# Embedding lookup, pairwise dot interaction and three-layer MLP over 512 samples

A Trainium2 kernel in raw Bass, and a series of changes to it. Each change is traced through the code, then its result is given.

Small tables are looked up on PE as one-hot matmuls with the table split into high and low parts, and the other features are gathered by GpSimd and transposed on PE in groups of up to four. Each such move lands in one of two PSUM ring banks, and ACT or DVE copies it into `cols`, from which PE forms the pairwise products ("gram"). DVE picks the pairs into `z`, DMA stores and reloads them as `zt`, and PE, ACT and DVE run three MLP layers for each of four tiles. PE, ACT and DVE all walk the same Python list `steps`, and counting semaphores such as `s_h1`, `s_h2m`, `s_h2`, `s_ym` and `s_y` order every hand-over between them.

## The inputs

The reference program's inputs, by name, type and shape:

~~~text
r_dense_features: float32 [512, 128]
ids: int32 [512, 26]
tbl_0: float32 [1000, 128]
tbl_1: float32 [1000, 128]
tbl_2: float32 [12500, 128]
tbl_3: float32 [125000, 128]
tbl_4: float32 [1000, 128]
tbl_5: float32 [1250, 128]
tbl_6: float32 [12500, 128]
tbl_7: float32 [1000, 128]
tbl_8: float32 [12500, 128]
tbl_9: float32 [12500, 128]
tbl_10: float32 [1250, 128]
tbl_11: float32 [12500, 128]
tbl_12: float32 [1000, 128]
tbl_13: float32 [1250, 128]
tbl_14: float32 [1250, 128]
tbl_15: float32 [1000, 128]
tbl_16: float32 [1000, 128]
tbl_17: float32 [12500, 128]
tbl_18: float32 [12500, 128]
tbl_19: float32 [1250, 128]
tbl_20: float32 [1250, 128]
tbl_21: float32 [12500, 128]
tbl_22: float32 [1250, 128]
tbl_23: float32 [1000, 128]
tbl_24: float32 [1000, 128]
tbl_25: float32 [1250, 128]
W_top1: float32 [479, 512]
b_top1: float32 [512]
W_top2: float32 [512, 256]
b_top2: float32 [256]
W_top3: float32 [256, 1]
~~~

## The kernel

This version passes the check below.

~~~python
import concourse.bass as bass
from concourse import mybir
from contextlib import ExitStack
P = 128
D = 128
TILES = 4
NF = 27
SLOTS = (NF - 1) // 2
NPAIR = NF * SLOTS
ZC = 3
ZP = NPAIR // ZC
H1, H2 = 512, 256
N1, N2 = H1 // P, H2 // P
QUADS = 4
QG = P // QUADS
HALVES = 2
GH = QG // HALVES
TR = 125
ROWS = [1000, 1000, 12500, 125000, 1000, 1250, 12500, 1000, 12500, 12500, 1250, 12500, 1000, 1250,
        1250, 1000, 1000, 12500, 12500, 1250, 1250, 12500, 1250, 1000, 1000, 1250]
N_ONEHOT = 10
ONEHOT = sorted(range(len(ROWS)), key=lambda f: ROWS[f])[:N_ONEHOT]
GATHERED = [f for f in range(len(ROWS)) if f not in ONEHOT]
ORDER = [0] + [1 + f for f in ONEHOT + GATHERED]
GRP = 4
GROUPS = [GATHERED[i:i + GRP] for i in range(0, len(GATHERED), GRP)]
KMAX = max(ROWS[f] for f in ONEHOT) // TR
KH = KMAX // 2
TB = 3
RING = 2
GATHERS_PER_TABLE, GATHERS_AHEAD = 3.3, 4
OHB = 4
C_ID = 0
C_ROW = C_ID + P
C_NEG = C_ROW + 18
C_FAR = C_NEG + 18
C_LAST = C_FAR + SLOTS
C_END = C_LAST + SLOTS
def row_at(k, row, base):
    at = base + (0 if k == 8 else 8) + row
    return slice(at, at + 1)
def partner(k, i):
    if i == k:
        return NF - 1
    return k if k < i <= k + SLOTS else k + SLOTS
def build(nc, dense, ids, ids_rows, tables, consts, w1z, w1d, b1, w2, b2, w3, z_dram, out):
    f32, f32r, i32 = mybir.dt.float32, mybir.dt.float32r, mybir.dt.int32
    ALU, ACT = mybir.AluOpType, mybir.ActivationFunctionType
    groups = [("group", t, g) for t in range(TILES) for g in range(len(GROUPS))]
    steps = [("dense",)]
    for j in range(N_ONEHOT):
        steps.append(("onehot", j))
        while (groups[0][1] * len(GATHERED) + (groups[0][2] + 1) * GRP
               <= GATHERS_AHEAD + GATHERS_PER_TABLE * (j + 1)):
            steps.append(groups.pop(0))
    def take(t, n):
        while n and groups and groups[0][1] <= t:
            steps.append(groups.pop(0))
            n -= 1
    take(0, GRP)
    steps.append(("gram", 0, 0))
    take(1, 1)
    steps.append(("gram", 0, 1))
    take(1, NF)
    steps.append(("gram", 1, 0))
    take(2, 1)
    steps.append(("gram", 1, 1))
    take(2, 1)
    steps.append(("mlp1", 0))
    take(2, 1)
    steps.append(("mlp2", 0))
    take(2, 1)
    steps += [("mlp1", 1), ("mlp3", 0)]
    take(2, NF)
    steps += [("mlp2", 1), ("gram", 2, 0), ("mlp3", 1)]
    take(3, 1)
    steps.append(("gram", 2, 1))
    take(3, NF)
    steps += [("gram", 3, 0), ("gram", 3, 1), ("mlp1", 2), ("mlp2", 2), ("mlp3", 2)]
    steps += [("mlp1", 3), ("mlp2", 3), ("mlp3", 3)]
    moves = [s for s in steps if s[0] in ("dense", "onehot", "group")]
    by_dve = [n for n, s in enumerate(moves) if s[0] == "group" and s[2] % 2 == 0]
    with ExitStack() as ctx:
        def sb(name, shape, dt=f32):
            return ctx.enter_context(nc.sbuf_tensor(name, shape, dt))
        def sem(name):
            return ctx.enter_context(nc.semaphore(name))
        ids_sb = sb("ids_sb", [P, TILES, len(ROWS)], i32)
        const_sb = sb("const_sb", [P, C_END])
        dense_sb = sb("dense_sb", [P, TILES, D])
        dense_t = sb("dense_t", [D, TILES, P])
        emb = sb("emb", [P, TILES, len(GATHERED), D])
        cols = sb("cols", [D, TILES, P, NF])
        ids_row = sb("ids_row", [P, TB, TILES * P], i32)
        table = sb("table", [TR, TB, KMAX, D])
        table_hi = sb("table_hi", [TR, 2, KMAX, D], f32r)
        table_lo = sb("table_lo", [TR, 2, KMAX, D], f32r)
        onehot = sb("onehot", [TR, OHB, KH, TILES * P], f32r)
        distance = sb("distance", [TR, 2, TILES * P])
        z = sb("z", [P, 2, SLOTS, QG])
        zt = sb("zt", [P, 2, ZC, P])
        w1z_sb = sb("w1z_sb", [P, ZC, H1])
        w1d_sb = sb("w1d_sb", [D, H1])
        w2_sb = sb("w2_sb", [P, N1, H2])
        b2_sb = sb("b2_sb", [P, N2])
        w3_sb = sb("w3_sb", [P, N2])
        h1 = sb("h1", [P, N1, P])
        h2 = sb("h2", [P, N2, P])
        y_sb = sb("y_sb", [P, TILES])
        def bank(name):
            return ctx.enter_context(nc.psum_tensor(name, [P, 512], f32))
        ring = [bank(f"ring{i}") for i in range(RING)]
        gram = [bank(f"gram{i}") for i in range(HALVES)]
        h1_ps = [bank(f"h1_ps{i}") for i in range(2)]
        h2_ps = [bank(f"h2_ps{i}") for i in range(N2)]
        ident = const_sb[:, C_ID:C_ID + P]
        s_ids, s_const, s_dense, s_w1, s_w2 = map(sem, ("s_ids", "s_const", "s_dense", "s_w1", "s_w2"))
        s_gather = [[sem(f"s_gather{t}_{g}") for g in range(len(GROUPS))] for t in range(TILES)]
        s_table = [sem(f"s_table{i}") for i in range(TB)]
        s_idrow = [sem(f"s_idrow{i}") for i in range(TB)]
        s_hi, s_lo, s_oh = sem("s_hi"), sem("s_lo"), sem("s_oh")
        s_dist, s_oha = sem("s_dist"), sem("s_oha")
        s_ohused = sem("s_ohused")
        s_full = sem("s_full")
        s_act, s_dve = sem("s_act"), sem("s_dve")
        s_clear = sem("s_clear")
        s_ones = sem("s_ones")
        s_gram = sem("s_gram")
        s_near, s_far, s_z = sem("s_near"), sem("s_far"), sem("s_z")
        s_store = [sem(f"s_store{i}") for i in range(2)]
        s_zt = [sem(f"s_zt{i}") for i in range(2)]
        s_h1m, s_h1 = sem("s_h1m"), sem("s_h1")
        s_h1d = sem("s_h1d")
        s_h2m, s_h2, s_h2d = sem("s_h2m"), sem("s_h2"), sem("s_h2d")
        s_ym, s_y, s_out = sem("s_ym"), sem("s_y"), sem("s_out")
        def empties(n):
            if n in by_dve:
                return s_dve, by_dve.index(n) + 1
            return s_act, n + 1 - len([m for m in by_dve if m < n])
        def filled(n):
            if moves[n][0] == "onehot":
                return s_ohused, 2 * (moves[n][1] + 1)
            return s_full, len([m for m in moves[:n + 1] if m[0] != "onehot"])
        def ktiles(j):
            return ROWS[ONEHOT[j]] // TR
        def column_out(n):
            s = moves[n]
            if s[0] == "group":
                at = 1 + N_ONEHOT + GRP * s[2]
                return cols[:, s[1], :, at:at + len(GROUPS[s[2]])].rearrange("d p f -> d f p")
            return cols[:, :, :, 0 if s[0] == "dense" else 1 + s[1]]
        def column_in(n):
            s = moves[n]
            if s[0] == "group":
                k = len(GROUPS[s[2]])
                return ring[n % RING][:, 0:k * P].rearrange("d (f p) -> d f p", p=P)
            return ring[n % RING][:, :].rearrange("d (t p) -> d t p", p=P)
        def z_rows(t):
            return z_dram[t].rearrange("(k i) (q g) -> q i k g", i=NF, q=QUADS)
        block = ctx.enter_context(nc.Block())
        @block.sync
        def _(sp):
            def load_table(j):
                k = ktiles(j)
                if j >= TB:
                    sp.wait_ge(s_lo, j - TB + 1)
                    sp.wait_ge(s_oh, 2 * (j - TB + 1))
                    sp.wait_ge(s_oha, 2 * (j - TB + 1))
                sp.dma_start(ids_row[:, j % TB, :],
                             ids_rows[ONEHOT[j]:ONEHOT[j] + 1, :].to_broadcast([P, TILES * P])
                             ).then_inc(s_idrow[j % TB], 16)
                rows = tables[ONEHOT[j]].rearrange("(p k) d -> p k d", k=k)
                for a, b in ((0, TR // 16 * 16), (TR // 16 * 16, TR)):
                    sp.dma_start(table[a:b, j % TB, 0:k, :], rows[a:b]).then_inc(s_table[j % TB], 16)
            for j in range(N_ONEHOT // 2):
                load_table(j)
            sp.dma_start(w1z_sb[0:ZP, :, :], w1z).then_inc(s_w1, 16)
            sp.dma_start(w1z_sb[ZP:ZP + 1, 0, :], b1).then_inc(s_w1, 16)
            sp.dma_start(w1d_sb[:], w1d).then_inc(s_w1, 16)
            sp.dma_start(w2_sb[:], w2.rearrange("(k p) n -> p k n", p=P)).then_inc(s_w2, 16)
            sp.dma_start(b2_sb[:], b2).then_inc(s_w2, 16)
            sp.dma_start(w3_sb[:], w3).then_inc(s_w2, 16)
            for j in range(N_ONEHOT // 2, N_ONEHOT):
                load_table(j)
            sp.wait_ge(s_ones, 1)
            for t in range(TILES):
                sp.wait_ge(s_z, HALVES * (t + 1))
                for q in (range(QUADS) if t < TILES - 1 else range(QUADS // 2)):
                    sp.dma_start(z_rows(t)[q], z[32 * q:32 * q + NF, t % 2]).then_inc(s_store[t % 2], 16)
                sp.wait_ge(s_store[t % 2], 16 * QUADS * (t // 2 + 1))
                if t >= 2:
                    sp.wait_ge(s_h1m, 2 * (t - 1))
                sp.dma_start(zt[0:ZP, t % 2], z_dram[t].rearrange("(c p) b -> p c b", p=ZP)
                             ).then_inc(s_zt[t % 2], 16)
            sp.wait_ge(s_y, TILES)
            sp.dma_start(out.rearrange("(p t) o -> p (t o)", t=TILES), y_sb[:]).then_inc(s_out, 16)
            sp.wait_ge(s_out, 16)
        @block.gpsimd
        def _(pool):
            pool.wait_ge(s_ids, 16)
            for t in range(TILES):
                for n, f in enumerate(GATHERED):
                    nc.gpsimd.indirect_dma_start(
                        emb[:, t, n, :], None, tables[f],
                        bass.IndirectOffsetOnAxis(ap=ids_sb[:, t, f:f + 1], axis=0),
                    ).then_inc(s_gather[t][n // GRP], 16)
        @block.tensor
        def _(pe):
            n = 0
            def claim():
                if n >= RING:
                    pe.wait_ge(*empties(n - RING))
            pe.wait_ge(s_const, 16)
            for s in steps:
                if s[0] == "dense":
                    pe.wait_ge(s_dense, 16)
                    for t in range(TILES):
                        last = nc.tensor.transpose(ring[0][:, t * P:(t + 1) * P], dense_sb[:, t, :], ident)
                    last.then_inc(s_full, 1)
                    n += 1
                elif s[0] == "onehot":
                    j, k = s[1], ktiles(s[1])
                    claim()
                    pe.wait_ge(s_hi, j + 1)
                    pe.wait_ge(s_lo, j + 1)
                    for half in range(2):
                        pe.wait_ge(s_oh, 2 * j + half + 1)
                        for c in range(k // 2):
                            if c == k // 2 - 1:
                                pe.wait_ge(s_oha, 2 * j + half + 1)
                            row = half * (k // 2) + c
                            for part in (table_hi, table_lo):
                                last = nc.tensor.matmul(
                                    ring[n % RING][:, :], part[:, j % 2, row, :],
                                    onehot[:, (2 * j + half) % OHB, c, :],
                                    start=(row == 0 and part is table_hi),
                                    stop=(row == k - 1 and part is table_lo))
                        if half == 0:
                            last.then_inc(s_ohused, 1)
                    last.then_inc(s_ohused, 1)
                    n += 1
                elif s[0] == "group":
                    _, t, g = s
                    claim()
                    pe.wait_ge(s_gather[t][g], 16 * len(GROUPS[g]))
                    for i in range(len(GROUPS[g])):
                        last = nc.tensor.transpose(ring[n % RING][:, i * P:(i + 1) * P],
                                                   emb[:, t, GRP * g + i, :], ident)
                    last.then_inc(s_full, 1)
                    n += 1
                elif s[0] == "gram":
                    _, t, half = s
                    if half == 0:
                        at = max(moves.index(("onehot", N_ONEHOT - 1)),
                                 moves.index(("group", t, len(GROUPS) - 1)))
                        for engine in (True, False):
                            pe.wait_ge(*empties(max(m for m in range(at + 1) if (m in by_dve) == engine)))
                    if t == 0:
                        pe.wait_ge(s_clear, 1)
                    else:
                        pe.wait_ge(s_z, HALVES * (t - 1) + half + 1)
                    for g in range(GH):
                        for q in range(QUADS):
                            x = cols[:, t, QG * q + GH * half + g, :]
                            last = nc.tensor.matmul(
                                gram[half][32 * q:32 * q + NF, NF * g:NF * (g + 1)], x, x,
                                start=True, stop=True, tile_position=(0, 32 * q))
                    last.then_inc(s_gram, 1)
                elif s[0] == "mlp1":
                    t = s[1]
                    if t == 0:
                        pe.wait_ge(s_w1, 48)
                        pe.wait_ge(s_w2, 48)
                    if t:
                        pe.wait_ge(s_h1, t)
                        pe.wait_ge(s_h1d, t)
                    for m in range(N1):
                        o = h1_ps[m // 2][:, (m % 2) * P:(m % 2 + 1) * P]
                        nc.tensor.matmul(o, w1d_sb[:, m * P:(m + 1) * P], dense_t[:, t, :],
                                         start=(m % 2 == 0), stop=False, skip_group_check=True)
                    pe.wait_ge(s_zt[t % 2], 16 * (t // 2 + 1))
                    for m in range(N1):
                        o = h1_ps[m // 2][:, (m % 2) * P:(m % 2 + 1) * P]
                        for c in range(ZC):
                            k = ZP + 1 if c == 0 else ZP
                            last = nc.tensor.matmul(o, w1z_sb[0:k, c, m * P:(m + 1) * P],
                                                    zt[0:k, t % 2, c, :], start=False,
                                                    stop=(c == ZC - 1), skip_group_check=True)
                        if m % 2:
                            last.then_inc(s_h1m, 1)
                elif s[0] == "mlp2":
                    t = s[1]
                    for m in range(N2):
                        if m == 0 and t:
                            pe.wait_ge(s_h2, t)
                            pe.wait_ge(s_h2d, t)
                            pe.wait_ge(s_y, t)
                        for c in range(N1):
                            if m == 0 and c == 0:
                                pe.wait_ge(s_h1, t + 1)
                            if m == 0 and c == 2:
                                pe.wait_ge(s_h1d, t + 1)
                            last = nc.tensor.matmul(h2_ps[m][:, 0:P], w2_sb[:, c, m * P:(m + 1) * P],
                                                    h1[:, c, :], start=(c == 0), stop=(c == N1 - 1))
                        last.then_inc(s_h2m, 1)
                else:
                    t = s[1]
                    for m in range(N2):
                        pe.wait_ge(*((s_h2, t + 1) if m == 0 else (s_h2d, t + 1)))
                        last = nc.tensor.matmul(h2_ps[0][:, P:P + 1], h2[:, m, :], w3_sb[:, m:m + 1],
                                                start=(m == 0), stop=(m == N2 - 1))
                    last.then_inc(s_ym, 1)
        @block.scalar
        def _(act):
            act.dma_start(ids_sb[:], ids).then_inc(s_ids, 16)
            act.dma_start(const_sb[:], consts).then_inc(s_const, 16)
            act.dma_start(dense_sb[:], dense.rearrange("(p t) d -> p t d", t=TILES)).then_inc(s_dense, 16)
            def share(j):
                k = ktiles(j)
                act.wait_ge(s_idrow[j % TB], 16 * (j // TB + 1))
                if j:
                    act.wait_ge(s_oha, 2 * j)
                for half in range(2):
                    row = (half + 1) * (k // 2) - 1
                    nc.scalar.activation(distance[:, half, :], ids_row[0:TR, j % TB, :], ACT.Abs,
                                         bias=const_sb[0:TR, row_at(k, row, C_NEG)]).then_inc(s_dist, 1)
                for half in range(2):
                    h = 2 * j + half
                    if h >= OHB:
                        act.wait_ge(s_ohused, h - OHB + 1)
                    act.wait_ge(s_dist, h + 1)
                    nc.scalar.activation(onehot[:, h % OHB, k // 2 - 1, :], distance[:, half, :], ACT.Relu,
                                         bias=1.0, scale=-1.0).then_inc(s_oha, 1)
            def part_hi(j):
                act.wait_ge(s_table[j % TB], 32 * (j // TB + 1))
                if j >= 2:
                    act.wait_ge(s_ohused, 2 * (j - 1))
                nc.scalar.activation(table_hi[:, j % 2, 0:ktiles(j), :], table[:, j % TB, 0:ktiles(j), :],
                                     ACT.Copy).then_inc(s_hi, 1)
            part_hi(0)
            act.wait_ge(s_const, 16)
            share(0)
            n = 0
            for s in steps:
                if s in moves:
                    if s[0] == "dense":
                        act.wait_ge(s_full, n + 1)
                        nc.scalar.activation(dense_t[:], column_in(n), ACT.Copy)
                    if s[0] == "onehot" and s[1] + 1 < N_ONEHOT:
                        part_hi(s[1] + 1)
                        share(s[1] + 1)
                    if n not in by_dve:
                        act.wait_ge(*filled(n))
                        nc.scalar.activation(column_out(n), column_in(n), ACT.Copy).then_inc(s_act, 1)
                    n += 1
                elif s == ("gram", TILES - 1, HALVES - 1):
                    act.wait_ge(s_z, HALVES * TILES)
                    for q in range(QUADS // 2, QUADS):
                        act.dma_start(z_rows(s[1])[q], z[32 * q:32 * q + NF, s[1] % 2]).then_inc(s_store[s[1] % 2], 16)
                elif s[0] == "mlp1":
                    t = s[1]
                    act.wait_ge(s_h1m, 2 * t + 1)
                    if t:
                        act.wait_ge(s_h2m, N2 * t)
                    nc.scalar.activation(h1[:, 0:2, :], h1_ps[0][:, 0:2 * P].rearrange("p (m b) -> p m b", b=P),
                                         ACT.Relu).then_inc(s_h1, 1)
                elif s[0] == "mlp2":
                    t = s[1]
                    act.wait_ge(s_h2m, N2 * t + 1)
                    if t:
                        act.wait_ge(s_ym, t)
                    nc.scalar.activation(h2[:, 0, :], h2_ps[0][:, 0:P], ACT.Relu,
                                         bias=b2_sb[:, 0:1]).then_inc(s_h2, 1)
        @block.vector
        def _(dve):
            for half in range(HALVES):
                last = nc.vector.memset(gram[half][:, :], 0.0)
            last.then_inc(s_clear, 1)
            nc.vector.memset(zt[96:P, :, :, :], 1.0).then_inc(s_ones, 1)
            dve.wait_ge(s_const, 16)
            def prepare(j):
                k = ktiles(j)
                dve.wait_ge(s_table[j % TB], 32 * (j // TB + 1))
                dve.wait_ge(s_hi, j + 1)
                if j >= 2:
                    dve.wait_ge(s_ohused, 2 * (j - 1))
                nc.vector.tensor_tensor(table_lo[:, j % 2, 0:k, :], table[:, j % TB, 0:k, :],
                                        table_hi[:, j % 2, 0:k, :].bitcast(f32),
                                        ALU.subtract).then_inc(s_lo, 1)
                dve.wait_ge(s_idrow[j % TB], 16 * (j // TB + 1))
                for half in range(2):
                    h = 2 * j + half
                    if h >= OHB:
                        dve.wait_ge(s_ohused, h - OHB + 1)
                    for c in range(k // 2 - 1):
                        row = half * (k // 2) + c
                        last = nc.vector.tensor_scalar(
                            onehot[:, h % OHB, c, :], ids_row[0:TR, j % TB, :],
                            const_sb[0:TR, row_at(k, row, C_ROW)], None, ALU.is_equal)
                    last.then_inc(s_oh, 1)
            prepare(0)
            n = 0
            for s in steps:
                if s[0] == "onehot" and s[1] + 1 < N_ONEHOT:
                    prepare(s[1] + 1)
                if s in moves:
                    if n in by_dve:
                        dve.wait_ge(*filled(n))
                        nc.vector.tensor_copy(column_out(n), column_in(n)).then_inc(s_dve, 1)
                    n += 1
                elif s[0] == "gram":
                    _, t, half = s
                    if t >= 2:
                        dve.wait_ge(s_store[t % 2], 16 * QUADS * (t // 2))
                    dve.wait_ge(s_gram, HALVES * t + half + 1)
                    g = gram[half][:, 0:GH * NF].rearrange("p (g j) -> p j g", j=NF)
                    o = z[:, t % 2, :, GH * half:GH * (half + 1)]
                    far, last = (const_sb[:, c:c + SLOTS].bitcast(i32).unsqueeze(2).to_broadcast([P, SLOTS, GH])
                                 for c in (C_FAR, C_LAST))
                    nc.vector.tensor_copy(o, g[:, 0:SLOTS, :]).then_inc(s_near, 1)
                    dve.wait_ge(s_near, HALVES * t + half + 1)
                    nc.vector.copy_predicated(o, far, g[:, SLOTS:2 * SLOTS, :]).then_inc(s_far, 1)
                    dve.wait_ge(s_far, HALVES * t + half + 1)
                    nc.vector.copy_predicated(o, last, g[:, NF - 1:NF, :].to_broadcast([P, SLOTS, GH])
                                              ).then_inc(s_z, 1)
                elif s[0] == "mlp1":
                    t = s[1]
                    dve.wait_ge(s_h1m, 2 * t + 2)
                    if t:
                        dve.wait_ge(s_h2m, N2 * t)
                    nc.vector.tensor_scalar(h1[:, 2:4, :], h1_ps[1][:, 0:2 * P].rearrange("p (m b) -> p m b", b=P),
                                            0.0, None, ALU.max).then_inc(s_h1d, 1)
                elif s[0] == "mlp2":
                    t = s[1]
                    dve.wait_ge(s_h2m, N2 * t + 2)
                    if t:
                        dve.wait_ge(s_ym, t)
                    nc.vector.tensor_scalar(h2[:, 1, :], h2_ps[1][:, 0:P], b2_sb[:, 1:2], 0.0,
                                            ALU.add, ALU.max).then_inc(s_h2d, 1)
                elif s[0] == "mlp3":
                    t = s[1]
                    dve.wait_ge(s_ym, t + 1)
                    nc.vector.tensor_copy(y_sb[:, t:t + 1], h2_ps[0][:, P:P + 1]).then_inc(s_y, 1)
def kernel(**inputs):
    import numpy as np
    import concourse.bacc as bacc
    from concourse.bass_utils import run_bass_kernel_spmd
    nc = bacc.Bacc("TRN2", target_bir_lowering=False, num_devices=1)
    arrays = {}
    def given(name, a):
        arrays[name] = a = np.ascontiguousarray(a)
        return nc.dram_tensor(name, a.shape, mybir.dt.from_np(a.dtype), kind="ExternalInput").ap()
    ids = np.asarray(inputs["ids"]).reshape(P, TILES, len(ROWS))
    w1 = np.asarray(inputs["W_top1"])
    iu, ju = np.triu_indices(NF, k=1)
    row_of = {(int(a), int(b)): r for r, (a, b) in enumerate(zip(iu, ju))}
    pair_rows = []
    consts = np.zeros((P, C_END), np.float32)
    consts[:, C_ID:C_ID + P] = np.eye(P)
    rows = np.concatenate([np.arange(P * k).reshape(P, k) for k in (8, 10)], axis=1)
    consts[:, C_ROW:C_ROW + 18] = rows
    consts[:, C_NEG:C_NEG + 18] = -rows
    for k in range(SLOTS):
        for i in range(NF):
            j = partner(k, i)
            a, b = sorted((ORDER[i], ORDER[j]))
            pair_rows.append(row_of[a, b])
            at = {k: None, k + SLOTS: C_FAR, NF - 1: C_LAST}[j] if i != k else C_LAST
            if at is not None:
                consts[i::32, at + k] = 1.0
    args = [
        given("dense", inputs["r_dense_features"]),
        given("ids", ids),
        given("ids_rows", ids.transpose(2, 1, 0).reshape(len(ROWS), TILES * P)),
        [given(f"tbl_{f}", inputs[f"tbl_{f}"]) for f in range(len(ROWS))],
        given("consts", consts),
        given("w1z", w1[pair_rows].reshape(ZC, ZP, H1).transpose(1, 0, 2)),
        given("w1d", w1[NPAIR:]),
        given("b1", np.asarray(inputs["b_top1"]).reshape(1, H1)),
        given("w2", inputs["W_top2"]),
        given("b2", np.asarray(inputs["b_top2"]).reshape(N2, P).T),
        given("w3", np.asarray(inputs["W_top3"]).reshape(N2, P).T),
        nc.dram_tensor("z_dram", (TILES, NPAIR, P), mybir.dt.float32, kind="Internal").ap(),
        nc.dram_tensor("y", (TILES * P, 1), mybir.dt.float32, kind="ExternalOutput").ap(),
    ]
    build(nc, *args)
    r = run_bass_kernel_spmd(nc, [arrays], core_ids=[0])
    return r.results[0]["y"]
~~~

## The check

Each version is built for the chip and then run in the instruction-level simulator with its race detector on. The run must end, and the outputs must be finite and agree with the reference within bounds. A version can fail by a data race (a PSUM bank conflict among them), a semaphore race, a deadlock, NaN or inf, wrong values, a read of memory that it has not written, or a refusal by the build. The simulator fills memory that was never written with NaN and refuses most reads of bytes that still belong to an earlier tile.

## Change 1, to the kernel above

~~~diff
--- before.py
+++ after.py
@@ -364,8 +364,6 @@
                         act.wait_ge(s_h2m, N2 * t)
                     nc.scalar.activation(h1[:, 0:2, :], h1_ps[0][:, 0:2 * P].rearrange("p (m b) -> p m b", b=P),
                                          ACT.Relu).then_inc(s_h1, 1)
-                elif s[0] == "mlp2":
-                    t = s[1]
                     act.wait_ge(s_h2m, N2 * t + 1)
                     if t:
                         act.wait_ge(s_ym, t)
~~~

The change removes the scalar engine's separate "mlp2" branch, so ACT computes `h2[:, 0, :]` directly after its `h1` activation in the "mlp1" step. Two things are to be checked: whether every ring claim PE makes between ("mlp1", t) and ("mlp2", t) can be met while ACT waits on `s_h2m`, and whether the `s_ym` wait still keeps `h2[:, 0, :]` intact until tile t-1's mlp3 matmuls have read it.

Between ("mlp1", 0) and ("mlp2", 0) `steps` holds one move, group 3 of tile 2, which is move 22 counted from dense as 0. PE's `claim` for it waits on move 20, group 1 of tile 2. That index is odd, so ACT drains move 20, and it does so before it enters ("mlp1", 0). PE therefore fills move 22 and reaches ("mlp2", 0), which needs only `s_h1` and `s_h1d` at 1. `s_h2m` rises, ACT leaves its wait and drains move 22 next. No move stands between the two steps of tiles 1, 2 and 3.

Before writing `h2[:, 0, :]` ACT still runs `act.wait_ge(s_ym, t)`. `s_ym` rises once per tile on the second mlp3 matmul, and the Trainium skill's page "TensorE: Matmul & The Clock Gate" states that matmuls complete in program order, so count t covers every read by tile t-1. ("mlp3", 0) precedes ("mlp2", 1) on PE and needs `s_h2` at 1, which ACT raised in ("mlp1", 0). ("mlp3", 1) and ("mlp3", 2) precede ("mlp1", 2) and ("mlp1", 3). Both places hold.

Verdict: it passes the check.

Result: the version passed the check.

## Change 2, to the kernel above

~~~diff
--- before.py
+++ after.py
@@ -303,8 +303,6 @@
                             last = nc.tensor.matmul(h2_ps[m][:, 0:P], w2_sb[:, c, m * P:(m + 1) * P],
                                                     h1[:, c, :], start=(c == 0), stop=(c == N1 - 1))
                         last.then_inc(s_h2m, 1)
-                else:
-                    t = s[1]
                     for m in range(N2):
                         pe.wait_ge(*((s_h2, t + 1) if m == 0 else (s_h2d, t + 1)))
                         last = nc.tensor.matmul(h2_ps[0][:, P:P + 1], h2[:, m, :], w3_sb[:, m:m + 1],
~~~

The change removes the `else` branch on PE, so the mlp3 matmuls into `h2_ps[0][:, P:P + 1]` follow the mlp2 matmuls in the same step. Two things are to be checked: whether ACT and DVE can raise `s_h2` and `s_h2d` to t+1 while PE waits inside ("mlp2", t), and whether the result in `h2_ps[0]` stays untouched until DVE has copied it and raised `s_y`.

PE's ("mlp2", t) first raises `s_h2m` to 2t + 2 and only then waits for `s_h2` and `s_h2d` at t + 1. ACT's ("mlp2", t) needs `s_h2m` at 2t + 1 and `s_ym` at t; DVE's needs 2t + 2 and t. `s_ym` reached t at the end of PE's ("mlp2", t-1). On the way ACT drains group 3 of tile 2 before ("mlp2", 0), which PE filled earlier, and DVE passes ("mlp3", 0) before ("mlp2", 1), whose `s_ym` count of 1 is present. Both counts therefore rise. ("mlp3", t) matches no PE branch, so `s_ym` still rises once per tile.

The result sits in column `P` of `h2_ps[0]`. ACT has read columns `0:P` by the time `s_h2` rises, so the mlp3 write meets no reader. PE's next write to that bank is in the following ("mlp2", t), behind `pe.wait_ge(s_y, t)`, which only DVE's copy satisfies. For tile 1 DVE does ("gram", 2, 0) first; PE issues that step right after ("mlp2", 1) and needs only `s_z` at 3 and drained moves. The result stays intact.

Verdict: it passes the check.

Result: the version passed the check.

## Change 3, on top of change 1

~~~diff
--- before.py
+++ after.py
@@ -364,6 +364,8 @@
                         act.wait_ge(s_h2m, N2 * t)
                     nc.scalar.activation(h1[:, 0:2, :], h1_ps[0][:, 0:2 * P].rearrange("p (m b) -> p m b", b=P),
                                          ACT.Relu).then_inc(s_h1, 1)
+                elif s[0] == "mlp2":
+                    t = s[1]
                     act.wait_ge(s_h2m, N2 * t + 1)
                     if t:
                         act.wait_ge(s_ym, t)
@@ -428,15 +430,11 @@
                         dve.wait_ge(s_h2m, N2 * t)
                     nc.vector.tensor_scalar(h1[:, 2:4, :], h1_ps[1][:, 0:2 * P].rearrange("p (m b) -> p m b", b=P),
                                             0.0, None, ALU.max).then_inc(s_h1d, 1)
-                elif s[0] == "mlp2":
-                    t = s[1]
                     dve.wait_ge(s_h2m, N2 * t + 2)
                     if t:
                         dve.wait_ge(s_ym, t)
                     nc.vector.tensor_scalar(h2[:, 1, :], h2_ps[1][:, 0:P], b2_sb[:, 1:2], 0.0,
                                             ALU.add, ALU.max).then_inc(s_h2d, 1)
-                elif s[0] == "mlp3":
-                    t = s[1]
                     dve.wait_ge(s_ym, t + 1)
                     nc.vector.tensor_copy(y_sb[:, t:t + 1], h2_ps[0][:, P:P + 1]).then_inc(s_y, 1)
 def kernel(**inputs):
~~~

The change restores ACT's "mlp2" branch and folds the vector engine's "mlp2" and "mlp3" work into its "mlp1" step. Two things are to be checked: whether PE can reach ("mlp3", t) through all intervening groups, grams and mlp1 steps while DVE waits on `s_ym`, and whether `h2[:, 1, :]` and `y_sb` are still written only after the matmuls they depend on.

Inside ("mlp1", 0) DVE raises `s_h1d`, then `s_h2d`, then waits for `s_ym` at 1. PE has group 3 of tile 2, ("mlp2", 0), ("mlp1", 1) and ("mlp3", 0) to pass. The group is move 22 and claims the bank of move 20, an odd group that ACT drained. ("mlp1", 1) needs `s_h1` and `s_h1d` at 1 and `zt`, whose `z` DVE finished in ("gram", 1, 1). ("mlp3", 0) needs `s_h2` from ACT's ("mlp2", 0) and `s_h2d` at 1. For tile 1 PE passes ("mlp2", 1), with `s_y` at 1, and ("gram", 2, 0), which needs `s_z` at 3 of the 4 raised and moves 21 and 22 drained. Tiles 2 and 3 have their three steps in a row.

DVE writes `h2[:, 1, :]` after `s_h2m` reaches 2t + 2, so `h2_ps[1]` is complete, and after `s_ym` reaches t, so tile t-1's mlp3 has read the old half. It writes `y_sb[:, t:t + 1]` after `s_ym` reaches t + 1. The "mlp2" and "mlp3" names match no DVE branch, so nothing is done twice.

Verdict: it passes the check.

Result: the version passed the check.

## Change 4, to the kernel above

~~~diff
--- before.py
+++ after.py
@@ -18,7 +18,7 @@
 TR = 125
 ROWS = [1000, 1000, 12500, 125000, 1000, 1250, 12500, 1000, 12500, 12500, 1250, 12500, 1000, 1250,
         1250, 1000, 1000, 12500, 12500, 1250, 1250, 12500, 1250, 1000, 1000, 1250]
-N_ONEHOT = 10
+N_ONEHOT = 9
 ONEHOT = sorted(range(len(ROWS)), key=lambda f: ROWS[f])[:N_ONEHOT]
 GATHERED = [f for f in range(len(ROWS)) if f not in ONEHOT]
 ORDER = [0] + [1 + f for f in ONEHOT + GATHERED]
~~~

The change lowers `N_ONEHOT` from 10 to 9, so one 1250-row table moves from the one-hot path to the gathers and each tile gets a fifth group of one feature. Two things are to be checked: whether `s_gather`, `column_in`, `column_out` and `empties` agree on the short group, and whether the regenerated `steps` order lets every ring claim and gram wait be met.

Seventeen gathered features give groups of 4, 4, 4, 4 and 1. GpSimd's feature 16 increments `s_gather[t][16 // 4]` once by 16, and PE waits for `16 * len(GROUPS[g])`, which is 16. `column_in` takes 128 ring columns, and `column_out` starts at 1 + 9 + 16 = 26, the last of the 27 columns in `cols`. Group 4 is even, so `by_dve` holds it, DVE copies it, and `empties` names `s_dve`. All four agree.

There are 30 moves. PE, ACT and DVE walk the same `steps`, and a claim for move n waits on move n-2, whose drain stands earlier in ACT's or DVE's walk and waits through `filled` for PE work of that earlier step; the waits ahead of it in that walk look to work of the same or earlier steps. Group 4 of tile 1 becomes move 19, before ("gram", 1, 0); group 4 of tile 2 is move 24, placed after ("mlp3", 0) and before ("gram", 2, 0); group 4 of tile 3 is move 29, before ("gram", 3, 0). The `at` values are 17, 19, 24 and 29, each already issued when its gram waits. Every claim and gram wait is met.

Verdict: it passes the check.

Result: the version passed the check.
